# A change to a kernel

A Trainium2 kernel in raw Bass. Each change is traced through the code before it is run; then its result is given, and at the end why.

## The inputs

The reference program's inputs, by name, type and shape:

~~~text
x: float32 [16, 256, 256]
ctx_768: float32 [16, 256, 192]
L0_xattn_Wq: float32 [256, 256]
L0_xattn_Wk: float32 [192, 256]
L0_xattn_Wv: float32 [192, 256]
L0_xattn_Wo: float32 [256, 256]
L0_xattn_bo: float32 [256]
L0_ffn_w_gate: int32 [768, 256]
L0_ffn_w_up: int32 [768, 256]
L0_ffn_w_down: int32 [256, 768]
~~~

## The kernel

This version passes the check below. Parts that the changes do not touch are left out, as marked.

~~~python
import concourse.bass as bass
from concourse import mybir
from contextlib import ExitStack
F32 = mybir.dt.float32
F16 = mybir.dt.float16
I32 = mybir.dt.int32
ALU = mybir.AluOpType
ACT = mybir.ActivationFunctionType
AXX = mybir.AxisListType.X
B, N, D = 16, 256, 256
C = 192
H, HD = 16, 16
FF = 768
P = 128
PAIRS = H // 2
GROUPS = H // 4
U = 512
NU = B * N // U
UT = U // P
TILES = B * N // P
DK = D // P
REST = C - P
CTX_TERMS = 5
assert 2 * REST == P
FT = FF // P
EPS = 1e-5
WS = 16.0
# ... lines 28 to 34 left out
def early(u):
    return isinstance(u, int) and u < 2
def block_program(nc, x, ctx_t, wq, wk, wv, wo, bo, wg, wu, wd, out):
    stack = ExitStack()
    with stack:
        def sb(name, shape, dt, where=stack):
            return where.enter_context(nc.sbuf_tensor(name, shape, dt))
        def sem(name, where=stack):
            return where.enter_context(nc.semaphore(name))
# ... lines 44 to 48 left out
        wo_h = sb("wo_h", [P, DK, D], F16)
        wo_l = sb("wo_l", [P, DK, D], F16)
        q_dram = nc.dram_tensor("q_split", (B, 2, 2, P, N), F16, kind="Internal").ap()
        k_dram = nc.dram_tensor("k_split", (B, 2, 2, P, N), F16, kind="Internal").ap()
        shapes = ([P, DK, FF], [P, DK, FF], [P, FT, D])
# ... lines 54 to 64 left out
        xt_h = [sb(f"xt_h{i}", [P, DK, U], F16) for i in range(2)]
        xt_l = [sb(f"xt_l{i}", [P, DK, U], F16) for i in range(2)]
        norm_buffers = (stats, mean_var, rstd, var_eps, xn, xt_h, xt_l)
        late = sb("late", [P, 3 * FT * U], F16)
        w_split = [late[:, DK * D * i:DK * D * (i + 1)].rearrange("p (k n) -> p k n", k=DK) for i in range(6)]
        rest = late[:, 6 * DK * D:]
        ctx_odd = [rest[:, DK * U * i:DK * U * (i + 1)].rearrange("p (k t) -> p k t", k=DK) for i in range(2)]
        qk_odd = [rest[:, DK * U * (i + 2):DK * U * (i + 3)].rearrange("p (b e t) -> p b e t", b=2, e=2)
# ... lines 73 to 76 left out
        project(nc, x, ctx_t, wq, wk, wv, wo, bo, x1, ident, half, eps, bo_bc, wo_h, wo_l, q_dram, k_dram,
# ... lines 78 to 82 left out
def ctx_terms(w_h, w_l, c_h, c_l):
    return [(w_h, c_h, 0, P), (w_l, c_h, 0, P), (w_h, c_l, 0, P), (w_h, c_h, 1, P), (w_h, c_l, 1, REST)]
# ... lines 85 to 95 left out
def project(nc, x, ctx_t, wq, wk, wv, wo, bo, x1, ident, half, eps, bo_bc, wo_h, wo_l, q_dram, k_dram,
            v_all, q_stack, k_stack, v_pad, norm_buffers, w_split, ctx_odd, qk_odd, q_stored, k_stored, qk_loaded):
    stack = ExitStack()
    with stack:
        def sb(name, shape, dt):
            return stack.enter_context(nc.sbuf_tensor(name, shape, dt))
        def sem(name):
            return stack.enter_context(nc.semaphore(name))
        w_raw = [sb(f"w_raw{i}", [P, DK, D], F32) for i in range(4)]
        wq_h, wq_l, wk_h, wk_l, wv_h, wv_l = w_split
        ctx_raw = [sb(f"ctx_raw{i}", [P, DK, U], F32) for i in range(2)]
        ctx_h = [sb("ctx_h0", [P, DK, U], F16)[:], ctx_odd[0]]
        ctx_l = [sb("ctx_l0", [P, DK, U], F16)[:], ctx_odd[1]]
        stats, mean_var, rstd, var_eps, xn, xt_h, xt_l = norm_buffers
        q_h, q_l, k_h, k_l = ([sb(f"{n}0", [P, 2, 2, N], F16)[:], odd]
                              for n, odd in zip(("q_h", "q_l", "k_h", "k_l"), qk_odd))
        ps_x = stack.enter_context(nc.psum_tensor("ps_x", [P, DK, U], F32))
        ps_q = stack.enter_context(nc.psum_tensor("ps_q", [P, 2, U], F32))
# ... lines 114 to 120 stand in the diff
        consts_ready = sem("consts_ready")
        ident_zero = sem("ident_zero")
        w_hi, w_lo = sem("w_hi"), sem("w_lo")
        stats_done, mv_done, var_done, rstd_done, xn_done = (sem(n) for n in (
            "stats_done", "mv_done", "var_done", "rstd_done", "xn_done"))
        first_ctx_hi, first_ctx_lo, ctx_split = sem("first_ctx_hi"), sem("first_ctx_lo"), sem("ctx_split")
        k_zeroed = sem("k_zeroed")
        xt_ready, xt_hi, xt_lo = sem("xt_ready"), sem("xt_hi"), sem("xt_lo")
        q_ready, q_hi, q_lo = sem("q_ready"), sem("q_hi"), sem("q_lo")
        k_ready, k_hi, k_lo = sem("k_ready"), sem("k_hi"), sem("k_lo")
        v_ready, v_copied = sem("v_ready"), sem("v_copied")
        def walk(eng, step):
            for u in range(2):
                step(u, u, 0, lambda d: u + d >= 0)
# ... lines 135 to 141 left out
        def _(sp):
            def load_unit(u, s):
                sp.dma_start(x1[:, bass.ds(UT * u, UT), :],
                             x[bass.ds(U * u, U), :].rearrange("(t p) d -> p t d", p=P)).then_inc(x_loaded[s], 16)
            def load_ctx(u, s):
                src = ctx_t[:, bass.ds(U * u, U)]
                sp.dma_start(ctx_raw[s][:, 0, :], src[0:P]).then_inc(ctx_loaded[s], 16)
                sp.dma_start(ctx_raw[s][0:REST, 1, :], src[P:C]).then_inc(ctx_loaded[s], 16)
                sp.dma_start(ctx_raw[s][REST:P, 1, :], src[P:C]).then_inc(ctx_loaded[s], 16)
            def store_unit(u, s):
                sp.wait_ge(k_hi, u + 1)
                sp.dma_start(k_dram[bass.ds(2 * u, 2), :, 0].rearrange("b e p t -> p (b e) t"),
                             k_h[s].rearrange("p b e t -> p (b e) t")).then_inc(k_stored[s], 16)
                sp.wait_ge(k_lo, 2 * u + 2)
                sp.dma_start(k_dram[bass.ds(2 * u, 2), :, 1].rearrange("b e p t -> p (b e) t"),
                             k_l[s].rearrange("p b e t -> p (b e) t")).then_inc(k_stored[s], 16)
                sp.wait_ge(q_hi, u + 1)
                sp.dma_start(q_dram[bass.ds(2 * u, 2), :, 0].rearrange("b e p t -> p (b e) t"),
                             q_h[s].rearrange("p b e t -> p (b e) t")).then_inc(q_stored[s], 16)
# ... lines 161 to 174 stand in the diff
            sp.dma_start(w_raw[1][:], wo.rearrange("(k p) n -> p k n", p=P)).then_inc(w_loaded[3], 16)
            sp.dma_start(bo_bc[:], bo.partition_broadcast(P)).then_inc(bo_loaded, 16)
            def step(u, s, turn, has):
                if has(2):
                    if isinstance(u, int) and u == 0:
                        sp.wait_ge(first_ctx_lo, 2)
                    else:
                        sp.wait_ge(ctx_split, 4 * u)
                    load_ctx(u + 2, s)
                if not has(2):
                    sp.wait_ge(k_stored[0], 32)
                    sp.wait_ge(q_stored[0], 32)
                    sp.wait_ge(q_zeroed, 1)
                    load_qk(sp, 0, 0, q_dram, k_dram, q_stack, k_stack, qk_loaded)
                store_unit(u, s)
            walk(sp, step)
            sp.wait_ge(bo_loaded, 16)
        @block.gpsimd
        def _(pool):
# ... lines 194 to 203 left out
            def rstd_unit(u, s):
                pool.wait_ge(mv_done, u + 1)
                if not (isinstance(u, int) and u == 0):
                    pool.wait_ge(rstd_done, u)
                nc.gpsimd.tensor_tensor(var_eps[:], mean_var[s][:, :, 1], eps[:], ALU.add).then_inc(var_done, 1)
                pool.wait_ge(var_done, u + 1)
                nc.gpsimd.tensor_tensor(rstd[s][:], var_eps[:], half[:], ALU.pow).then_inc(rstd_done, 1)
            def split_ctx(u, s):
                for k, rows in ((0, P), (1, REST)):
                    nc.gpsimd.tensor_copy(ctx_h[s][:, k, :], ctx_raw[s][:, k, :]).then_inc(ctx_split, 1)
                    pool.wait_ge(ctx_split, 4 * (u - 1) + 2 * k + 1)
                    nc.gpsimd.tensor_tensor(ctx_l[s][0:rows, k, :], ctx_raw[s][0:rows, k, :],
                                            ctx_h[s][0:rows, k, :], ALU.subtract).then_inc(ctx_split, 1)
            rstd_unit(0, 0)
            pool.wait_ge(ctx_loaded[1], 48)
            split_ctx(1, 1)
# ... lines 220 to 226 stand in the diff
                if not has(-2):
                    for r in range(2 * u, 2 * u + 2):
                        nc.gpsimd.memset(q_stack[r][:].rearrange("p a t -> p (a t)").bitcast(I32), 0).then_inc(q_zeroed, 1)
            walk(pool, step)
        @block.vector
        def _(dve):
            def stats_unit(u, s, turn):
                dve.wait_ge(x_loaded[s], 16 * (turn + 1))
                if not early(u):
                    dve.wait_ge(mv_done, u - 1)
                    dve.wait_ge(xn_done, u - 1)
                    dve.wait_ge(rstd_done, u - 1)
                for t in range(UT):
                    last = nc.vector.bn_stats(stats[s][:, t, :], x1[:, bass.ds(UT * u + t, 1), :].rearrange("p a d -> p (a d)"))
# ... lines 241 to 245 left out
            def normalise_unit(u, s):
                dve.wait_ge(rstd_done, u + 1)
                if not early(u):
                    dve.wait_ge(xt_ready, u - 1)
# ... lines 250 to 254 left out
            def low(dst, ps, hi, scale, done):
                nc.vector.scalar_tensor_tensor(out=dst, in0=ps, scalar=scale, in1=hi,
                                               op0=ALU.mult, op1=ALU.subtract).then_inc(done, 1)
            def xt_low(u, s):
                dve.wait_ge(xt_hi, u + 1)
                low(xt_l[s][:], ps_x[:], xt_h[s][:], 1.0, xt_lo)
            def k_low(u, s, turn):
# ... lines 262 to 264 left out
                for e in range(2):
                    low(k_l[s][:, :, e], ps_k[:, e].rearrange("p (b t) -> p b t", b=2), k_h[s][:, :, e], 1.0 / WS, k_lo)
            def q_low(u, s, turn):
                dve.wait_ge(q_hi, u + 1)
                if not early(u):
                    dve.wait_ge(q_stored[s], 32 * turn)
                for e in range(2):
                    low(q_l[s][:, :, e], ps_q[:, e].rearrange("p (b t) -> p b t", b=2), q_h[s][:, :, e], SC / WS, q_lo)
            def weight_low(n):
                raw, hi, lo = ((w_raw[2], wk_h, wk_l), (w_raw[3], wv_h, wv_l), (w_raw[0], wq_h, wq_l), (w_raw[1], wo_h, wo_l))[n]
                dve.wait_ge(w_hi, 2 * n + 2)
                low(lo[:, 0, :], raw[:, 0, :], hi[:, 0, :], WS, w_lo)
                if n < 2:
                    low(hi[REST:P, 1, :], raw[REST:P, 1, :], hi[REST:P, 1, :], WS, w_lo)
                else:
                    low(lo[:, 1, :], raw[:, 1, :], hi[:, 1, :], WS, w_lo)
            for k, rows in ((0, P), (1, REST)):
# ... lines 282 to 288 stand in the diff
            weight_low(1)
            weight_low(2)
            normalise_unit(0, 0)
            stats_unit(1, 1, 0)
            dve.wait_ge(stats_done, 2)
            aggregate_unit(1, 1)
            def first_step():
                k_low(0, 0, 0)
                xt_low(0, 0)
                stats_unit(2, 0, 1)
                dve.wait_ge(stats_done, 3)
                normalise_unit(1, 1)
                aggregate_unit(2, 0)
                q_low(0, 0, 0)
                xt_low(1, 1)
                weight_low(3)
# ... lines 305 to 321 left out
        def _(act):
            def xt_high(u, s):
                act.wait_ge(xt_ready, u + 1)
                if not early(u):
                    act.wait_ge(q_ready, u - 1)
                nc.scalar.activation(xt_h[s][:], ps_x[:], ACT.Copy).then_inc(xt_hi, 1)
            def k_high(u, s, turn):
                act.wait_ge(k_ready, u + 1)
                if not early(u):
                    act.wait_ge(k_stored[s], 32 * turn)
                nc.scalar.activation(k_h[s].rearrange("p b e t -> p e b t"),
                                     ps_k[:].rearrange("p e (b t) -> p e b t", b=2), ACT.Copy, scale=1.0 / WS).then_inc(k_hi, 1)
            def q_high(u, s, turn):
                act.wait_ge(q_ready, u + 1)
                if not early(u):
                    act.wait_ge(q_stored[s], 32 * turn)
                nc.scalar.activation(q_h[s].rearrange("p b e t -> p e b t"),
                                     ps_q[:].rearrange("p e (b t) -> p e b t", b=2), ACT.Copy, scale=SC / WS).then_inc(q_hi, 1)
            def v_copy(u):
                act.wait_ge(v_ready, u + 1)
                nc.scalar.activation(v_all[:, bass.ds(UT * u, UT), :].rearrange("p t n -> p (t n)"),
# ... lines 343 to 349 stand in the diff
                nc.scalar.activation(k_stack[r][:].rearrange("p a e t -> p (a e t)").bitcast(F32),
# ... lines 351 to 361 stand in the diff
                    act.dma_start(x1[:, bass.ds(UT * (u + 2), UT), :],
                                  x[bass.ds(U * (u + 2), U), :].rearrange("(t p) d -> p t d", p=P)).then_inc(x_loaded[s], 16)
                k_high(u, s, turn)
                if not has(-1):
                    xt_high(0, 0)
                    v_copy(0)
                q_high(u, s, turn)
                if has(1):
                    xt_high(u + 1, 1 - s)
                if has(-1):
                    v_copy(u)
                else:
                    weight_high(3)
                if not has(-2):
                    for r in ((1,), (2, 3))[u]:
# ... lines 377 to 379 left out
        def _(pe):
            def transpose_x(u, s, first):
                pe.wait_ge(xn_done, u + 1)
                if not first:
                    pe.wait_ge(xt_lo, u)
                for k in range(DK):
                    for t in range(UT):
                        last = nc.tensor.transpose(ps_x[:, k, P * t:P * (t + 1)], xn[s][:, t, P * k:P * (k + 1)], ident[:])
                last.then_inc(xt_ready, 1)
            def project_q(u, s, first):
                pe.wait_ge(xt_lo, u + 1)
                if not first:
                    pe.wait_ge(q_lo, 2 * u)
                for e in range(2):
                    cols = slice(P * e, P * (e + 1))
                    for n, (w, v) in enumerate(((wq_h, xt_h), (wq_l, xt_h), (wq_h, xt_l))):
                        for k in range(DK):
                            last = nc.tensor.matmul(ps_q[:, e, :], w[:, k, cols], v[s][:, k, :],
                                                    start=(n + k == 0), stop=(n == 2 and k == DK - 1))
# ... lines 399 to 412 stand in the diff
            def project_v(u, s, first):
                if not first:
                    pe.wait_ge(v_copied, u)
                for t in range(UT):
                    for n, (w, v, k, rows) in enumerate(ctx_terms(wv_h, wv_l, ctx_h[s], ctx_l[s])):
                        last = nc.tensor.matmul(ps_v[:, t // 2, D * (t % 2):D * (t % 2 + 1)],
                                                v[0:rows, k, P * t:P * (t + 1)], w[0:rows, k, :],
                                                start=(n == 0), stop=(n == CTX_TERMS - 1))
                last.then_inc(v_ready, 1)
            def step(u, s, turn, has):
                project_k(u, s, not has(-1))
                if not has(-1):
                    pe.wait_ge(consts_ready, 3)
                    transpose_x(0, 0, True)
                    pe.wait_ge(w_lo, 4)
                    project_v(0, 0, True)
                    pe.wait_ge(w_lo, 6)
# ... lines 430 to 435 left out
def attend_and_feed(nc, x1, ident, bo_bc, wo_h, wo_l, q_dram, k_dram, v_all, q_stack, k_stack, v_pad,
# ... lines 437 to 439 left out
    with stack:
        def sb(name, shape, dt):
            return stack.enter_context(nc.sbuf_tensor(name, shape, dt))
        def sem(name):
            return stack.enter_context(nc.semaphore(name))
# ... lines 445 to 451 left out
        ot_h = sb("ot_h", [P, DK, N], F16)
        ot_l = sb("ot_l", [P, DK, N], F16)
        ps_s = [stack.enter_context(nc.psum_tensor(f"ps_s{i}", [P, 2, 2, N], F32)) for i in range(2)]
        ps_ms = stack.enter_context(nc.psum_tensor("ps_ms", [P, 2, 2, N], F32))
# ... lines 456 to 460 left out
        w_loaded = [sem(f"w_loaded{n}") for n in range(2)]
# ... lines 462 to 464 left out
        max_cleared, v_padded, bo_added = sem("max_cleared"), sem("v_padded"), sem("bo_added")
# ... lines 466 to 474 left out
        def walk_batches(eng, start, step):
# ... lines 476 to 480 left out
            for i in range(start + LOOPS * RING, B):
                step(i, i, lambda d: (i + d) // RING, lambda d: i + d < B)
        wq_h, wq_l, wk_h, wk_l, wv_h, wv_l = w_split
# ... lines 484 to 488 left out
        stats, mean_var, rstd, var_eps, xn, xt_h, xt_l = norm_buffers
        last_xt_h, last_xt_l = xt_h[1], xt_l[1]
# ... lines 491 to 493 left out
        assert (B - 4) % RING == 0
        w32 = [k_stack[n][:].rearrange("p a e t -> p (a e t)").bitcast(F32)[:, 0:DK * FF]
               .rearrange("p (k n) -> p k n", n=w16[n].shape[2]) for n in range(3)]
        silu = [sb(f"feed_silu{i}", [P, U], F32) for i in range(2)]
        assert 2 * FT * U + 2 * DK * U <= TILES * D
        v_flat = v_all[:].rearrange("p t n -> p (t n)")
        hid_f = [v_flat[:, FT * U * i:FT * U * (i + 1)].rearrange("p (f t) -> p f t", f=FT) for i in range(2)]
        xt_f = [v_flat[:, 2 * FT * U + DK * U * i:2 * FT * U + DK * U * (i + 1)].rearrange("p (k t) -> p k t", k=DK)
                for i in range(2)]
        hid_h = [late[:, FT * U * i:FT * U * (i + 1)].rearrange("p (f t) -> p f t", f=FT) for i in range(2)]
        hid_l = [late[:, 2 * FT * U:].rearrange("p (f t) -> p f t", f=FT),
                 probs[1][:].rearrange("p a e k q -> p (a e k q)")[:, 0:FT * U // 2].bitcast(F16)
                 .rearrange("p (f t) -> p f t", f=FT)]
        ps_x = ps_ms[:].rearrange("p e h k -> p e (h k)")
# ... lines 508 to 512 left out
        xt_ready, xt_full, xt_hi, xt_lo = sem("feed_xt_ready"), sem("feed_xt_full"), sem("feed_xt_hi"), sem("feed_xt_lo")
        gu_ready, silu_done, hid_done, hid_hi, hid_lo = (sem("feed_" + n) for n in (
            "gu_ready", "silu_done", "hid_done", "hid_hi", "hid_lo"))
# ... lines 516 to 527 left out
        def _(sp):
# ... lines 529 to 531 left out
            def load_w_chunk(c):
# ... lines 533 to 535 left out
                sp.dma_start(w_chunk(c), w.rearrange("(k p) n -> p k n", p=P)[:, parts * (c % 2):parts * (c % 2 + 1)]).then_inc(w_loaded[c % 2], 16)
            def step(i, r, turn, has):
# ... lines 538 to 545 left out
                if not has(3):
                    n = i - (B - 3)
# ... lines 548 to 560 left out
            last = bass.ds(B - 2, 2)
# ... lines 562 to 581 left out
            for r in range(RING):
                sp.wait_ge(qk_loaded[r], 16 * QK_DMAS * B // RING)
                sp.wait_ge(max_loaded[r], 16 * B // RING)
            def unit_step(u, s, has):
                if has(1):
                    sp.wait_ge(y_done, u + 1)
                    sp.dma_start(out[bass.ds(U * u, U), :].rearrange("(t p) d -> p t d", p=P),
                                 x1[:, bass.ds(UT * u, UT), :]).then_inc(stored[s], 16)
                else:
                    for h in range(2):
                        sp.wait_ge(y_done, NU + h)
                        rows = bass.ds(U * u + U // 2 * h, U // 2)
# ... lines 594 to 599 left out
        def _(pool):
            def pad_v(b, r):
                nc.gpsimd.tensor_copy(v_pad[r][:, :, :, 0:HD],
                                      v_all[:, bass.ds(2 * b, 2), :].rearrange("p t (h d) -> p t h d", h=H)).then_inc(v_padded, 1)
# ... lines 604 to 626 left out
            for c in range(6):
                parts = w16[c // 2].shape[1] // 2
                pool.wait_ge(w_loaded[c % 2], 16 * (c // 2 + 1))
# ... lines 630 to 651 left out
        def _(dve):
# ... lines 653 to 673 left out
            def residual_attn(b):
# ... lines 675 to 677 left out
                nc.vector.scalar_tensor_tensor(out=tiles, in0=ps_c, scalar=1.0 / WS, in1=tiles,
                                               op0=ALU.mult, op1=ALU.add).then_inc(res_done, 1)
            def step(i, r, turn, has):
                for p in range(PAIRS):
# ... lines 682 to 696 left out
                        if p == 4:
                            ot_low(i - 1)
                        if p == 7:
                            residual_attn(i - 1)
                    if not has(1):
                        if p == 0:
                            stats_unit(0, 0, True)
                        if p == 1:
                            dve.wait_ge(stats_done, 1)
                            aggregate_unit(0, 0)
                        if p == 3:
                            normalise_unit(0, 0, True)
                        if p == 5:
                            stats_unit(1, 1, True)
# ... lines 711 to 717 stand in the diff
                    dve.wait_ge(mv_done, u - 1)
                    dve.wait_ge(xn_done, u - 1)
                    dve.wait_ge(rstd_done, u - 1)
                for t in range(UT):
                    last = nc.vector.bn_stats(stats[s][:, t, :], x1[:, bass.ds(UT * u + t, 1), :].rearrange("p a d -> p (a d)"))
                last.then_inc(stats_done, 1)
            def aggregate_unit(u, s):
                for t in range(UT):
                    last = nc.vector.bn_aggr(mean_var[s][:, t, :], stats[s][:, t, :])
                last.then_inc(mv_done, 1)
            def normalise_unit(u, s, first):
                dve.wait_ge(rstd_done, u + 1)
                if not first:
                    dve.wait_ge(xt_ready, u - 1)
# ... lines 732 to 736 left out
            def xt_low(u, s):
                dve.wait_ge(xt_hi, u + 1)
                nc.vector.tensor_tensor(xt_l[s][:], ps_x, xt_h[s][:], ALU.subtract).then_inc(xt_lo, 1)
            def hidden(u, s, f, first):
                dve.wait_ge(silu_done, FT * u + f + 1)
                if f == 0 and first:
                    dve.wait_ge(v_padded, B)
                if f == 0 and not first:
                    dve.wait_ge(y_ready, u - 1)
                    dve.wait_ge(hid_hi, FT * (u - 1))
                nc.vector.scalar_tensor_tensor(out=hid_f[s][:, f, :], in0=ps_u[f % 2], scalar=W_SCALE * HS,
                                               in1=silu[f % 2][:], op0=ALU.mult, op1=ALU.mult).then_inc(hid_done, 1)
            def hidden_low(u, s, f):
                dve.wait_ge(hid_hi, FT * u + f + 1)
                nc.vector.tensor_tensor(hid_l[s][:, f, :], hid_f[s][:, f, :], hid_h[s][:, f, :],
                                        ALU.subtract).then_inc(hid_lo, 1)
            def residual_ff(u):
                dve.wait_ge(y_ready, u + 1)
                tiles = x1[:, bass.ds(UT * u, UT), :].rearrange("p t d -> p (t d)")
                nc.vector.scalar_tensor_tensor(out=tiles, in0=ps_y.rearrange("p t d -> p (t d)"),
                                               scalar=W_SCALE / HS, in1=tiles,
# ... lines 758 to 763 stand in the diff
                            normalise(B - 1, f - 1)
                        if f == 4:
                            ot_low(B - 1)
                        if f == 5:
# ... lines 768 to 774 stand in the diff
                            xt_low(u + 1, 1 - s)
                        if has(2) and has(-1):
                            stats_unit(u + 2, s, False)
                            dve.wait_ge(stats_done, u + 3)
                        if has(-1):
                            residual_ff(u - 1)
                        if has(2) and has(-1):
                            aggregate_unit(u + 2, s)
                if not has(-1):
                    stats_unit(u + 2, s, False)
                hidden_low(u, s, FT - 1)
                if not has(-1):
                    dve.wait_ge(stats_done, u + 3)
                    aggregate_unit(u + 2, s)
            def last_low(e, ps, hi, lo, scale, high, low):
                dve.wait_ge(high, e + 1)
                nc.vector.scalar_tensor_tensor(out=lo[:, :, e], in0=ps[:, e], scalar=scale,
                                               in1=hi[:, :, e], op0=ALU.mult, op1=ALU.subtract).then_inc(low, 1)
            nc.vector.tensor_copy(diag[:], ident[0:2, 0:2].unsqueeze(2).to_broadcast([2, 2, N])).then_inc(diag_made, 1)
            dve.wait_ge(max_cleared, 2)
            for n in range(PAIRS + 4):
                reduce_pair(n // PAIRS, n // PAIRS, n % PAIRS, True)
                if n in (1, 3):
                    last_low((n - 1) // 2, ps_s[0], last_k_h, last_k_l, 1.0 / WS, last_k_hi, last_k_lo)
                if n in (5, 7):
                    last_low((n - 5) // 2, ps_s[1], last_q_h, last_q_l, SC / WS, last_q_hi, last_q_lo)
# ... lines 801 to 809 left out
        def _(act):
# ... lines 811 to 817 left out
            def copy_pv(b, g, first):
# ... lines 819 to 821 left out
                nc.scalar.activation(o_t[:, g, :], ps_o[:, 0:N], ACT.Copy).then_inc(pv_copied, 1)
            def ot_high(b, first):
# ... lines 824 to 826 left out
                nc.scalar.activation(ot_h[:].rearrange("p k t -> p (k t)"), ps_c, ACT.Copy).then_inc(ot_hi, 1)
            def copy_max(b, r, turn):
                act.wait_ge(max_transposed, b + 1)
                if turn is not None:
                    act.wait_ge(max_loaded[(r + 2) % RING], 16 * turn)
                nc.scalar.activation(max_t[r % 2][:], ps_o[0:2 * H, N:N + P], ACT.Copy).then_inc(max_copied, 1)
            def step(i, r, turn, has):
                for p in range(PAIRS):
                    if p == 0 and has(-1):
                        copy_pv(i - 1, 3, False)
                    if has(0):
                        if p in (2, 4, 6):
                            copy_pv(i, p // 2 - 1, not has(-1))
                        exp_pair(i, p, not has(-1))
                    if p == 3 and has(-1):
                        ot_high(i - 1, not has(-2))
# ... lines 843 to 857 stand in the diff
                    act.wait_ge(hid_done, FT * u + f - 1)
                nc.scalar.activation(silu[f % 2][:], ps_g[f % 2], ACT.Silu, scale=W_SCALE).then_inc(silu_done, 1)
            def hidden_high(u, s, f, first):
                act.wait_ge(hid_done, FT * u + f + 1)
                if f == 0 and not first:
                    act.wait_ge(y_ready, u - 1)
                    act.wait_ge(hid_lo, FT * (u - 1))
# ... lines 865 to 879 stand in the diff
                nc.scalar.activation(hi[:, :, e], ps[:, e], ACT.Copy, scale=scale).then_inc(high, 1)
            act.wait_ge(k_stored[1], 32 * (NU // 2 - 1))
            act.wait_ge(q_stored[1], 32 * (NU // 2 - 1))
            last_high(0, ps_s[0], last_k_h, 1.0 / WS, last_k_ready, last_k_hi)
            last_high(1, ps_s[0], last_k_h, 1.0 / WS, last_k_ready, last_k_hi)
            last_high(0, ps_s[1], last_q_h, SC / WS, last_q_ready, last_q_hi)
            last_high(1, ps_s[1], last_q_h, SC / WS, last_q_ready, last_q_hi)
            copy_max(0, 0, None)
            for h in range(2):
                act.wait_ge(last_v_ready, 2 * h + 2)
# ... lines 890 to 895 stand in the diff
            def score_for_max(b, r, turn, p, first, halves=(0, 1)):
                if p == 0 and 0 in halves:
                    pe.wait_ge(qk_loaded[r], 16 * QK_DMAS * (turn + 1))
                for h in halves:
                    if not (first and p == 0):
                        pe.wait_ge(half_reduced, H * b + 2 * p + h - 1)
                    nc.tensor.matmul(ps_m[h].rearrange("q e k -> q (e k)"), q_stack[r][0:ROW_MAX, p, P * h:P * (h + 1)],
                                     k_stack[r][0:ROW_MAX, p, :, :].rearrange("r e k -> r (e k)"),
                                     start=True, stop=True).then_inc(half_scored, 1)
            def score_pair(b, r, turn, p, first):
                if p == 0:
                    pe.wait_ge(max_loaded[r], 16 * (turn + 1))
                if not (first and p < 2):
                    pe.wait_ge(pair_exp, PAIRS * b + p - 1)
# ... lines 910 to 914 left out
            def weigh_values(b, r, g, first):
                if g == 0:
                    pe.wait_ge(v_padded, b + 1)
# ... lines 918 to 925 left out
            def transpose_max(b, r):
                pe.wait_ge(half_reduced, H * b + H)
                if not (isinstance(b, int) and b == 0):
# ... lines 929 to 938 left out
            def transpose_o(b):
                pe.wait_ge(normed, 2 * b + 2)
                for k in range(DK):
# ... lines 942 to 945 left out
            def project_o(b, halves=(0, 1)):
                if 0 in halves:
                    pe.wait_ge(ot_lo, b + 1)
                for h in halves:
                    for n, (o, w) in enumerate(((ot_h, wo_h), (ot_h, wo_l), (ot_l, wo_h))):
                        for k in range(DK):
                            last = nc.tensor.matmul(ps_c[:, D * h:D * (h + 1)], o[:, k, P * h:P * (h + 1)], w[:, k, :],
                                                    start=(n + k == 0), stop=(n == 2 and k == DK - 1))
# ... lines 954 to 960 left out
            def step(i, r, turn, has):
                for p in range(PAIRS):
# ... lines 963 to 969 left out
                            pe.wait_ge(res_done, i - 1)
                        back(i - 1, p - 1)
                    if p == 3 and has(-1):
                        transpose_o(i - 1)
                    if p == 4 and has(1):
                        transpose_max(i + 1, (r + 1) % RING)
                    if p in (5, 7) and has(-1):
                        project_o(i - 1, (p // 2 - 2,))
                    if p in (2, 4, 6) and has(0):
                        weigh_values(i, r % RING, p // 2 - 1, not has(-1))
                    if p == 4 and not has(1):
                        pe.wait_ge(half_reduced, H * B)
                        transpose_x(0, 0, True)
            def transpose_x(u, s, first):
# ... lines 984 to 989 stand in the diff
                last.then_inc(xt_ready, 1)
# ... lines 991 to 996 stand in the diff
                    pe.wait_ge(hid_done, FT * u + f - 1)
                for n, ps in ((0, ps_g), (1, ps_u)):
                    terms = [(w16[n], xt_h[s]), (w16[n], xt_l[s])] if split else [(w32[n], xt_f[s])]
                    for m, (w, v) in enumerate(terms):
                        for k in range(DK):
                            last = nc.tensor.matmul(ps[f % 2], w[:, k, P * f:P * (f + 1)], v[:, k, :],
                                                    start=(m + k == 0), stop=(m == len(terms) - 1 and k == DK - 1))
                last.then_inc(gu_ready, 1)
            def down(u, s, first, split):
                pe.wait_ge(hid_lo, FT * u + FT)
                if first:
                    pe.wait_ge(res_done, B)
                else:
                    pe.wait_ge(y_done, u)
                terms = [(hid_h[s], w16[2]), (hid_l[s], w16[2])] if split else [(hid_f[s], w32[2])]
                for t in range(UT):
                    for m, (v, w) in enumerate(terms):
                        for f in range(FT):
                            last = nc.tensor.matmul(ps_y[:, t, :], v[:, f, P * t:P * (t + 1)], w[:, f, :],
                                                    start=(m + f == 0), stop=(m == len(terms) - 1 and f == FT - 1))
                last.then_inc(y_ready, 1)
            def down_last(u, s, split):
                pe.wait_ge(y_done, u)
                terms = [(hid_h[s], w16[2]), (hid_l[s], w16[2])] if split else [(hid_f[s], w32[2])]
                def products(t, parts):
                    for f in parts:
                        for m, (v, w) in enumerate(terms):
                            last = nc.tensor.matmul(ps_y[:, t, :], v[:, f, P * t:P * (t + 1)], w[:, f, :],
                                                    start=(m + f == 0), stop=(m == len(terms) - 1 and f == FT - 1))
                    return last
                pe.wait_ge(hid_lo, FT * u + FT - 1)
                for t in (0, 2):
                    products(t, range(FT - 1))
                pe.wait_ge(hid_lo, FT * u + FT)
                products(0, (FT - 1,))
                products(1, range(FT)).then_inc(y_ready, 1)
                products(2, (FT - 1,))
                products(3, range(FT)).then_inc(y_ready, 1)
            def whole(split):
                def unit_step(u, s, has):
                    for f in range(FT):
                        gate_up(u, s, f, not has(-1), split)
                        if f == 2 and has(1):
                            transpose_x(u + 1, 1 - s, False)
                        if f == 3 and has(-1):
                            down(u - 1, 1 - s, not has(-2), split)
                        if not has(-1):
                            if f == 0:
                                weigh_values(B - 1, (B - 1) % RING, GROUPS - 1, False)
                            if f == 1:
                                pe.wait_ge(res_done, B - 1)
                                back(B - 1, 0)
                            if f == 2:
                                back(B - 1, 1)
                            if f == 3:
                                transpose_o(B - 1)
                            if f == 5:
                                project_o(B - 1)
                walk_units(pe, unit_step)
                down_last(NU - 1, 1, split)
# ... lines 1057 to 1062 left out
            def last_k(part):
                e, second = part // 2, part % 2
                for n in range(3 * second, 3 + 2 * second):
                    w, v, k, rows = ctx_terms(wk_h, wk_l, last_ctx_h, last_ctx_l)[n]
# ... lines 1067 to 1071 left out
            def last_q(part):
                e, second = part // 2, part % 2
                products = [(w, v, k) for w, v in ((wq_h, last_xt_h), (wq_l, last_xt_h), (wq_h, last_xt_l))
                            for k in range(DK)]
# ... lines 1076 to 1098 left out
def kernel(**inputs):
# ... lines 1100 to 1105 left out
    arrays = {
        "x": _np.asarray(inputs["x"]).reshape(B * N, D),
        "ctx_t": _np.asarray(inputs["ctx_768"]).transpose(2, 0, 1).reshape(C, B * N),
        "wq": by_row(inputs["L0_xattn_Wq"]),
        "wk": by_row(inputs["L0_xattn_Wk"]),
        "wv": inputs["L0_xattn_Wv"],
# ... lines 1112 to 1121 left out
    out = nc.dram_tensor("out_0_dram", (B * N, D), _mybir.dt.float32, kind="ExternalOutput").ap()
    block_program(nc, *args, out)
    r = _run(nc, [arrays], core_ids=[0])
    return r.results[0]["out_0_dram"].reshape(B, N, D)
~~~

## The check

Each version is built for the chip and then run in the instruction-level simulator with its race detector on. The run must end, and the outputs must be finite and agree with the reference within bounds. A version can fail by a data race, a semaphore race, a deadlock, NaN or inf, wrong values, a read of memory that it has not written, or a refusal by the build. The simulator fills memory that was never written with NaN and refuses most reads of bytes that still belong to an earlier tile.

## Change 1, to the kernel above

~~~diff
--- before.py
+++ after.py
@@ -114,7 +114,7 @@
         ps_k = stack.enter_context(nc.psum_tensor("ps_k", [P, 2, U], F32))
         ps_v = stack.enter_context(nc.psum_tensor("ps_v", [P, 2, U], F32))
         w_loaded = [sem(f"w_loaded_{n}") for n in ("k", "v", "q", "o")]
-        bo_loaded = sem("bo_loaded")
+        first_loaded, bo_loaded = sem("first_loaded"), sem("bo_loaded")
         x_loaded = [sem(f"x_loaded{i}") for i in range(2)]
         ctx_loaded = [sem(f"ctx_loaded{i}") for i in range(2)]
         q_zeroed = sem("q_zeroed")
@@ -161,14 +161,16 @@
                 sp.wait_ge(q_lo, 2 * u + 2)
                 sp.dma_start(q_dram[bass.ds(2 * u, 2), :, 1].rearrange("b e p t -> p (b e) t"),
                              q_l[s].rearrange("p b e t -> p (b e) t")).then_inc(q_stored[s], 16)
-            def load_kv_weight(n, raw, src):
-                sp.dma_start(raw[:, 0, :], src[0:P, :]).then_inc(w_loaded[n], 16)
-                sp.dma_start(raw[0:REST, 1, :], src[P:C, :]).then_inc(w_loaded[n], 16)
-                sp.dma_start(raw[REST:P, 1, :], src[P:C, :]).then_inc(w_loaded[n], 16)
-            load_ctx(0, 0)
-            load_kv_weight(0, w_raw[2], wk)
+            sp.dma_start(ctx_raw[0][:, 0, :], ctx_t[0:P, 0:U]).then_inc(first_loaded, 16)
+            sp.dma_start(w_raw[2][:, 0, :], wk[0:P, :]).then_inc(first_loaded, 16)
+            sp.dma_start(ctx_raw[0][0:REST, 1, :], ctx_t[P:C, 0:U]).then_inc(ctx_loaded[0], 16)
+            sp.dma_start(ctx_raw[0][REST:P, 1, :], ctx_t[P:C, 0:U]).then_inc(ctx_loaded[0], 16)
+            sp.dma_start(w_raw[2][0:REST, 1, :], wk[P:C, :]).then_inc(w_loaded[0], 16)
+            sp.dma_start(w_raw[2][REST:P, 1, :], wk[P:C, :]).then_inc(w_loaded[0], 16)
             load_unit(0, 0)
-            load_kv_weight(1, w_raw[3], wv)
+            sp.dma_start(w_raw[3][:, 0, :], wv[0:P, :]).then_inc(w_loaded[1], 16)
+            sp.dma_start(w_raw[3][0:REST, 1, :], wv[P:C, :]).then_inc(w_loaded[1], 16)
+            sp.dma_start(w_raw[3][REST:P, 1, :], wv[P:C, :]).then_inc(w_loaded[1], 16)
             sp.dma_start(w_raw[0][:], wq.rearrange("(k p) n -> p k n", p=P)).then_inc(w_loaded[2], 16)
             load_ctx(1, 1)
             load_unit(1, 1)
@@ -220,7 +222,7 @@
             rstd_unit(1, 1)
             def step(u, s, turn, has):
                 if has(2):
-                    pool.wait_ge(ctx_loaded[s], 48 * turn + 96)
+                    pool.wait_ge(ctx_loaded[s], 48 * turn + (80 if s == 0 else 96))
                     pool.wait_ge(v_ready, u + 1)
                     rstd_unit(u + 2, s)
                     split_ctx(u + 2, s)
@@ -282,7 +284,11 @@
                 dve.wait_ge(first_ctx_hi, k + 1)
                 nc.vector.tensor_tensor(ctx_l[0][0:rows, k, :], ctx_raw[0][0:rows, k, :], ctx_h[0][0:rows, k, :],
                                         ALU.subtract).then_inc(first_ctx_lo, 1)
-            weight_low(0)
+                dve.wait_ge(w_hi, k + 1)
+                if k == 0:
+                    low(wk_l[:, 0, :], w_raw[2][:, 0, :], wk_h[:, 0, :], WS, w_lo)
+                else:
+                    low(wk_h[REST:P, 1, :], w_raw[2][REST:P, 1, :], wk_h[REST:P, 1, :], WS, w_lo)
             stats_unit(0, 0, 0)
             dve.wait_ge(stats_done, 1)
             aggregate_unit(0, 0)
@@ -343,7 +349,7 @@
                                      ps_v[:].rearrange("p a b -> p (a b)"), ACT.Copy, scale=1.0 / WS).then_inc(v_copied, 1)
             def weight_high(n):
                 raw, hi = ((w_raw[2], wk_h), (w_raw[3], wv_h), (w_raw[0], wq_h), (w_raw[1], wo_h))[n]
-                act.wait_ge(w_loaded[n], 48 if n < 2 else 16)
+                act.wait_ge(w_loaded[n], 48 if n == 1 else 16)
                 nc.scalar.activation(hi[:, 0, :], raw[:, 0, :], ACT.Copy, scale=WS).then_inc(w_hi, 1)
                 nc.scalar.activation(hi[:, 1, :], raw[:, 1, :], ACT.Copy, scale=WS).then_inc(w_hi, 1)
             def zero_k(r):
@@ -351,11 +357,17 @@
                                      ident[:, 0:1].to_broadcast([P, PAIRS * N]), ACT.Copy, scale=0.0).then_inc(k_zeroed, 1)
             act.wait_ge(consts_ready, 3)
             zero_k(0)
-            act.wait_ge(ctx_loaded[0], 48)
-            for k in range(DK):
+            def first_ctx_high(k):
                 nc.scalar.activation(ctx_h[0][:, k, :], ctx_raw[0][:, k, :], ACT.Copy).then_inc(first_ctx_hi, 1)
-            for n in range(3):
-                weight_high(n)
+            act.wait_ge(first_loaded, 32)
+            first_ctx_high(0)
+            nc.scalar.activation(wk_h[:, 0, :], w_raw[2][:, 0, :], ACT.Copy, scale=WS).then_inc(w_hi, 1)
+            act.wait_ge(ctx_loaded[0], 32)
+            first_ctx_high(1)
+            act.wait_ge(w_loaded[0], 32)
+            nc.scalar.activation(wk_h[:, 1, :], w_raw[2][:, 1, :], ACT.Copy, scale=WS).then_inc(w_hi, 1)
+            weight_high(1)
+            weight_high(2)
             def step(u, s, turn, has):
                 if has(2):
                     act.wait_ge(x_loaded[s], 16 * turn + 16)
@@ -399,14 +411,17 @@
                 last.then_inc(q_ready, 1)
             def project_k(u, s, first):
                 if first:
-                    pe.wait_ge(first_ctx_lo, 2)
-                    pe.wait_ge(w_lo, 2)
+                    pe.wait_ge(first_ctx_lo, 1)
+                    pe.wait_ge(w_lo, 1)
                 else:
                     pe.wait_ge(ctx_split, 4 * u)
                     pe.wait_ge(k_lo, 2 * u)
                 for e in range(2):
                     cols = slice(P * e, P * (e + 1))
                     for n, (w, v, k, rows) in enumerate(ctx_terms(wk_h, wk_l, ctx_h[s], ctx_l[s])):
+                        if first and e == 0 and n == 3:
+                            pe.wait_ge(first_ctx_lo, 2)
+                            pe.wait_ge(w_lo, 2)
                         last = nc.tensor.matmul(ps_k[:, e, :], w[0:rows, k, cols], v[0:rows, k, :],
                                                 start=(n == 0), stop=(n == CTX_TERMS - 1))
                 last.then_inc(k_ready, 1)
@@ -711,7 +726,6 @@
                         if p == 6:
                             dve.wait_ge(stats_done, 2)
                             aggregate_unit(1, 1)
-                        if p == 7:
                             xt_low(0, 0)
             def stats_unit(u, s, first):
                 if not first:
@@ -758,6 +772,9 @@
                                                op0=ALU.mult, op1=ALU.add).then_inc(y_done, 1)
             def unit_step(u, s, has):
                 for f in range(FT):
+                    early_low = f == FT - 1 and not has(1)
+                    if early_low:
+                        hidden_low(u, s, f - 1)
                     hidden(u, s, f, not has(-2))
                     if not has(-1):
                         if f in (1, 2):
@@ -768,7 +785,7 @@
                             residual_attn(B - 1)
                     if f == 0 and has(1):
                         normalise_unit(u + 1, 1 - s, not has(-1))
-                    if f > 0:
+                    if f > 0 and not early_low:
                         hidden_low(u, s, f - 1)
                     if f == 3:
                         if has(1):
@@ -843,15 +860,20 @@
                     if p == 4 and has(1):
                         copy_max(i + 1, (r + 1) % RING, turn(-1) + 1 if has(-1) else None)
                     if p == 5 and not has(1):
-                        xt_copy(0, 0, True)
-            def xt_copy(u, s, first):
+                        first_xt_high()
+            def xt_copies(u, s, first):
                 act.wait_ge(xt_ready, u + 1)
-                if first:
-                    act.wait_ge(v_padded, B)
-                else:
+                if not first:
                     act.wait_ge(gu_ready, FT * (u - 1))
                 nc.scalar.activation(xt_f[s][:], ps_x, ACT.Copy).then_inc(xt_full, 1)
                 nc.scalar.activation(xt_h[s][:], ps_x, ACT.Copy).then_inc(xt_hi, 1)
+            def first_xt_high():
+                act.wait_ge(xt_ready, 1)
+                nc.scalar.activation(xt_h[0][:], ps_x, ACT.Copy).then_inc(xt_hi, 1)
+            def first_xt_whole():
+                act.wait_ge(v_padded, B)
+                act.wait_ge(xt_lo, 1)
+                nc.scalar.activation(xt_f[0][:], ps_x, ACT.Copy).then_inc(xt_full, 1)
             def gate_silu(u, f, first):
                 act.wait_ge(gu_ready, FT * u + f + 1)
                 if not (first and f < 2):
@@ -865,15 +887,18 @@
                 nc.scalar.activation(hid_h[s][:, f, :], hid_f[s][:, f, :], ACT.Copy).then_inc(hid_hi, 1)
             def unit_step(u, s, has):
                 for f in range(FT):
+                    early_high = f == FT - 1 and not has(1)
+                    if early_high:
+                        hidden_high(u, s, f - 1, False)
                     gate_silu(u, f, not has(-1))
                     if f == 0 and not has(-1):
                         copy_pv(B - 1, GROUPS - 1, False)
                     if f == 4 and not has(-1):
                         ot_high(B - 1, False)
-                    if f > 0:
+                    if f > 0 and not early_high:
                         hidden_high(u, s, f - 1, not has(-2))
                     if f == 2 and has(1):
-                        xt_copy(u + 1, 1 - s, not has(-1))
+                        xt_copies(u + 1, 1 - s, not has(-1))
                 hidden_high(u, s, FT - 1, False)
             def last_high(e, ps, hi, scale, ready, high):
                 act.wait_ge(ready, e + 1)
@@ -890,6 +915,7 @@
                 nc.scalar.activation(v_all[:, TILES - 4 + 2 * h:TILES - 2 + 2 * h, :].rearrange("p t n -> p (t n)"),
                                      ps_s[0][:, h].rearrange("p a b -> p (a b)"), ACT.Copy, scale=1.0 / WS).then_inc(last_v_copied, 1)
             walk_batches(act, 2, step)
+            first_xt_whole()
             walk_units(act, unit_step)
         @block.tensor
         def _(pe):
@@ -984,6 +1010,7 @@
                 pe.wait_ge(xn_done, u + 1)
                 if not first:
                     pe.wait_ge(xt_lo, u)
+                    pe.wait_ge(xt_full, u)
                 for k in range(DK):
                     for t in range(UT):
                         last = nc.tensor.transpose(ps_x[:, k, P * t:P * (t + 1)], xn[s][:, t, P * k:P * (k + 1)], ident[:])
@@ -991,6 +1018,8 @@
             def gate_up(u, s, f, first, split):
                 if f == 0:
                     pe.wait_ge(xt_lo, u + 1)
+                    if not split:
+                        pe.wait_ge(xt_full, u + 1)
                 if first and f < 2:
                     pe.wait_ge(pair_exp, PAIRS * B - 1 + f)
                 else:
~~~

### Trace

1. Hunks, in order.
- project semaphores: new `first_loaded`.
- SP: the first context and wk loads are split over `first_loaded`, `ctx_loaded[0]` and `w_loaded[0]`; the wv loads are inlined.
- Pool step: the wait on `ctx_loaded[s]` becomes 80 instead of 96 for slot 0.
- DVE prologue: wk's low halves are interleaved with the context lows (`w_hi`, `w_lo`).
- ACT: `weight_high` threshold, and an interleaved prologue.
- PE `project_k`: waits 1 and 1, then 2 and 2 before term 3.
- attend DVE: `xt_low(0, 0)` moves from p 7 to p 6.
- DVE `unit_step`: `early_low`.
- ACT step: `first_xt_high`, `xt_copies`, `first_xt_whole`.
- ACT `unit_step`: `early_high`.
- ACT tail: `first_xt_whole()` between the walks.
- PE: `transpose_x` and `gate_up` wait on `xt_full`.

2. Do the load counts add up? `first_loaded` gets 16 + 16, and ACT waits for 32, the full total. `w_loaded[0]` gets two DMAs, 32, and ACT waits for 32. `w_loaded[1]` keeps three DMAs, 48, and `48 if n == 1 else 16` matches n = 1, 2, 3. `ctx_loaded[0]` gets 32 for unit 0. The Trainium skill's DMA page says that only the full increment shows that data has landed; every one of these waits asks for the sum of all increments issued so far.

3. Can unit 2's load meet ACT's wait for `ctx_loaded[0]` at 32? SP issues `load_ctx(2, 0)` only after `sp.wait_ge(first_ctx_lo, 2)`. That second increment follows `first_ctx_hi` 2, which ACT issues after its wait of 32. So no foreign increment can arrive early.

4. Pool's threshold: at u = 0, turn 0, unit 2 brings slot 0 to 32 + 48 = 80, as waited. A middle trip, u = 2, turn 1, needs 128 = 32 + 2·48. Unit 4's load waits `ctx_split` at 8, which means units 1 and 2 are split and pool's wait for 80 is past. Slot 1 holds 48 for unit 1, and 96 for unit 3. `s` indexes Python lists, so `s == 0` is resolved at build.

5. ACT and DVE prologue. ACT order: ctx_h k 0, wk_h k 0 (`w_hi` 1), wait 32, ctx_h k 1, wait 32, wk_h k 1 (`w_hi` 2), then wv (3, 4) and wq (5, 6). DVE at k = 0 waits `first_ctx_hi` 1 and `w_hi` 1; at k = 1 it waits 2 and 2. The later `weight_low(1)` wants `w_hi` 4, and `weight_low(2)` wants 6. `w_lo` runs 1, 2, 4, 6, as PE's waits of 4 and 6 expect. DVE reads raw bytes that DMAs wrote, but ACT's wait comes before the increment DVE waits for. ACT never waits on DVE here, so there is no cycle.

6. Does PE's first group read anything too early? Terms 0 to 2 read wk_h, wk_l, ctx_h and ctx_l at k 0 only. `first_ctx_lo` 1 and `w_lo` 1 cover all four, the high halves through DVE's waits. Term 3 reads all 128 rows of wk_h k 1, where rows 64 to 127 were rewritten in place by the `low(wk_h[REST:P, 1, :], ...)` line; `w_lo` 2 comes after that. Term 4 reads 64 rows of ctx_l k 1, covered by `first_ctx_lo` 2. For e = 1 both waits are already past on this queue. A wait inside an open accumulation group is harmless: PE runs no other matmul in between, and the start flags are unchanged.

7. Moved `xt_low(0, 0)`: a deadlock at step 15? DVE at p 6 waits `xt_hi` 1. ACT gives it at p 5 after `xt_ready` 1. PE gives that at p 4 after `half_reduced` H·B (batch 15 was reduced a step earlier) and `xn_done` 1, from DVE's p 3. ACT's p 5 comes after pair 5's exponentials, which need PE's p 5 scores. PE's visible waits up to there on DVE are `ot_lo`, from DVE's p 4, and `res_done` for an older batch. No printed wait leads back to DVE's p 6 or p 7. The inner lines 682 to 696 and 963 to 969 are not printed.

8. Is `xt_h[0]` free when written without `v_padded`? `last_xt_h` is `xt_h[1]`; slot 0 is separate from `v_all`, so the dropped wait never protected it. `xt_f[0]` does lie in `v_all`, and `first_xt_whole` waits `v_padded` at B before writing it.

9. PSUM sharing in ps_x: could ACT and DVE both be in those banks? The skill's PSUM page makes even two reads by different engines on one bank and quadrant a collision. ACT's first read ends at `xt_hi` 1, DVE's read waits for that, and ACT's second read waits `act.wait_ge(xt_lo, 1)`. The three are a chain. For later units both ACT copies come before `xt_hi`, hence before DVE.

10. Could PE overwrite ps_x before ACT's late copy? `transpose_x(1, 1, False)` now waits `xt_lo` 1 and `xt_full` 1; for u = 7 it waits 7 and 7. `gate_up(0)` reading `xt_f[0]` waits `xt_full` 1 when not split; in the split form `xt_f` is not read. `gate_up`'s first banks are gated on `pair_exp`, not on ps_x.

11. Does `xt_copies` lose a needed wait? For unit 1, `first` is true and nothing guards `xt_f[1]` directly, but ACT has already passed `v_padded` B in `first_xt_whole` on the same queue. For unit 2 it waits `gu_ready` 6, the whole of unit 0. `xt_h[1]`'s reader `last_q` comes before the transposes on PE's in-order matmuls, and `xt_ready` 2 covers it.

12. `first_xt_whole` as a stall: it waits for pool's last pad and DVE's p 6 of step 15. PE's unit 0 then waits for it, but neither pool's pad nor DVE's p 6 needs unit 0. Previously ACT waited for the same `v_padded` value even earlier, at p 5.

13. Last unit, u = 7, f = 5. ACT does `hidden_high(4)` on `hid_done` 47, which DVE gave at f = 4 after `silu_done` 47 from ACT's f = 4. DVE's `hidden_low(4)` waits `hid_hi` 47, then `hidden(5)` waits `silu_done` 48. ACT's `gate_silu(5)` waits `gu_ready` 48, whose `gate_up(5)` needs only `hid_done` 46. Every edge points back. The `not early_*` guards drop the second call, so `hid_hi` and `hid_lo` still end at 48, and `down_last`'s waits of 47 and 48 hold the right slices.

14. Names and legality: `xt_copy` has no printed caller left, and the nested functions are defined before the walks call them. No operand shape changes; `low` takes 64-row operands from the same quadrant start as before.

15. Weighing: no fault was found. The riskiest access is ACT's late read of ps_x into `xt_f[0]`; it is closed before by `act.wait_ge(xt_lo, 1)` and after by `pe.wait_ge(xt_full, u)`. What remains is the lines not printed. The forecast is that the version passes.

Verdict before the run: it passes the check (chance of passing: 88 in 100).

### Result

The version passed the check.

## Why change 1 passed

A near version failed with a data race:

~~~text
PsumBankConflict: PSUM bank conflict (core 0): DVE READ(ps_ms) and the earlier Activation READ(ps_ms) both use PSUM bank 4, partitions 0-31, and nothing orders them: the earlier instruction is Activation instruction #279 and engine DVE is only synchronized with Activation instructions through #275.
Prior Instruction I-3066 : ACT Activation wait:S[v_padded]>=16 out=[dt.float32@v_all_set+6144:[[8192, 128], [1, 1024]]] in=[dt.float32@ps_ms_set:[[1024, 128], [1, 1024]], 0, 1, 0] func=ActivationFunctionType.Copy  update:S[feed_xt_full]++1
[cut]
~~~

From that version to this one:

~~~diff
--- before.py
+++ after.py
@@ -727,5 +727,4 @@
                             dve.wait_ge(stats_done, 2)
                             aggregate_unit(1, 1)
-                        if p == 7:
                             xt_low(0, 0)
             def stats_unit(u, s, first):
@@ -862,14 +861,18 @@
                         copy_max(i + 1, (r + 1) % RING, turn(-1) + 1 if has(-1) else None)
                     if p == 5 and not has(1):
-                        xt_high(0, 0, True)
-            def xt_high(u, s, first):
+                        first_xt_high()
+            def xt_copies(u, s, first):
                 act.wait_ge(xt_ready, u + 1)
                 if not first:
                     act.wait_ge(gu_ready, FT * (u - 1))
+                nc.scalar.activation(xt_f[s][:], ps_x, ACT.Copy).then_inc(xt_full, 1)
                 nc.scalar.activation(xt_h[s][:], ps_x, ACT.Copy).then_inc(xt_hi, 1)
-            def xt_whole(u, s):
-                if isinstance(u, int) and u == 0:
-                    act.wait_ge(v_padded, B)
-                nc.scalar.activation(xt_f[s][:], ps_x, ACT.Copy).then_inc(xt_full, 1)
+            def first_xt_high():
+                act.wait_ge(xt_ready, 1)
+                nc.scalar.activation(xt_h[0][:], ps_x, ACT.Copy).then_inc(xt_hi, 1)
+            def first_xt_whole():
+                act.wait_ge(v_padded, B)
+                act.wait_ge(xt_lo, 1)
+                nc.scalar.activation(xt_f[0][:], ps_x, ACT.Copy).then_inc(xt_full, 1)
             def gate_silu(u, f, first):
                 act.wait_ge(gu_ready, FT * u + f + 1)
@@ -896,6 +899,5 @@
                         hidden_high(u, s, f - 1, not has(-2))
                     if f == 2 and has(1):
-                        xt_high(u + 1, 1 - s, not has(-1))
-                        xt_whole(u + 1, 1 - s)
+                        xt_copies(u + 1, 1 - s, not has(-1))
                 hidden_high(u, s, FT - 1, False)
             def last_high(e, ps, hi, scale, ready, high):
@@ -914,5 +916,5 @@
                                      ps_s[0][:, h].rearrange("p a b -> p (a b)"), ACT.Copy, scale=1.0 / WS).then_inc(last_v_copied, 1)
             walk_batches(act, 2, step)
-            xt_whole(0, 0)
+            first_xt_whole()
             walk_units(act, unit_step)
         @block.tensor
~~~

ACT reads `ps_x` twice per unit, into `xt_h` and `xt_f`, and DVE's `xt_low` reads it too. The Trainium skill's PSUM page counts two engines reading one bank and quadrant as a collision, so these reads need an order even though nobody writes.

For unit 0 the order is a chain: `first_xt_high` raises `xt_hi`, `xt_low(0, 0)` waits for it and raises `xt_lo`, and `first_xt_whole` holds `act.wait_ge(xt_lo, 1)` before its read. For later units `xt_copies` fills `xt_f` first and puts `xt_hi` on the second copy, so both ACT reads precede DVE's.

The near version lacked both. Its `xt_whole(0, 0)` waited only for `v_padded`, and `xt_low` waited only for `xt_hi` from the earlier copy. The message shows this: the prior instruction waits `S[v_padded]>=16`, writes `v_all_set+6144` (2·6·512, the start of `xt_f[0]`) and updates `feed_xt_full`. DVE was synchronized only through #275, while that copy is #279. The DVE instruction is not named; likely it is `xt_low(0, 0)`. In its later units `xt_whole` also followed the `xt_hi` copy.

`pe.wait_ge(xt_full, u)` then keeps PE's next transposes behind ACT's late read.

On a chip. No chip run of this version is shown, and a pass in the simulator leaves that open.

The trace in hindsight. The forecast was right. Step 9 decided it: it named the read-against-read collision and the `xt_hi`, `xt_lo` chain that closes it, and step 10 closed the overwrite by PE. The recounted values agree: 80 and 128 in step 4, 47, 48 and 46 in step 13. Step 5's "ACT never waits on DVE here" leaves open who raises `consts_ready`, which is not printed. Step 7 rested partly on left-out lines, as it said, and step 11's place for `last_q` is also unprinted. Step 7's list of PE's visible waits was incomplete: it passed over `pe.wait_ge(normed, 2 * b + 2)` in `transpose_o` at p 3, whose raiser is not printed. The pass settles, in the simulator, the stall doubts of steps 7, 12 and 13.

To carry over. When a second copy out of a PSUM bank is moved later or split off on one engine, check that another engine's read of that bank is ordered against each copy, not only against the one that raises the semaphore; reads collide too.
